# A change to a kernel

A Trainium2 kernel in raw Bass. Each change is traced through the code before it is run; then its result is given, and at the end why.

## The inputs

From the reference program:

~~~python
kernel_name = 'mk_adaln_attn_ffn_d1_seqx_r8_e28fe4'
~~~

The reference program's inputs, by name, type and shape:

~~~text
x: float32 [8, 128, 512]
itok_B_3_7: int32 [8]
itok_B_0_23: int32 [8]
L0_cond_weight: float32 [8, 512, 512]
L0_attn_wq: float32 [512, 512]
L0_attn_wk: float32 [128, 512]
L0_attn_wv: float32 [128, 512]
L0_attn_wo: float32 [512, 512]
L0_cond2_W: float32 [512, 512]
L0_cond2_b: float32 [512]
L0_cond2_lora_As: float32 [32, 512, 16]
L0_cond2_lora_Bs: float32 [32, 16, 512]
L0_ffn_gate_q: int32 [1376, 512]
L0_ffn_gate_scale: float32 [1376]
L0_ffn_gate_A: float32 [512, 32]
L0_ffn_gate_B: float32 [32, 1376]
L0_ffn_up_q: int32 [1376, 512]
L0_ffn_up_scale: float32 [1376]
L0_ffn_up_A: float32 [512, 32]
L0_ffn_up_B: float32 [32, 1376]
L0_ffn_down_q: int32 [512, 1376]
L0_ffn_down_scale: float32 [512]
L0_ffn_down_A: float32 [1376, 32]
L0_ffn_down_B: float32 [32, 512]
~~~

## The kernel

This version passes the check below. Parts that the changes do not touch are left out, as marked.

~~~python
from contextlib import ExitStack
import concourse.bass as bass
from concourse import mybir
ALU = mybir.AluOpType
ACT = mybir.ActivationFunctionType
AX_X = mybir.AxisListType.X
F32 = mybir.dt.float32
F32R = mybir.dt.float32r
BF16 = mybir.dt.bfloat16
I32 = mybir.dt.int32
P = 128
H = 512
KB = H // P
B, S = 8, 128
HALVES = 2
NB = B // HALVES
T = NB * S
NH, NKV, HD = 32, 8, 16
GROUPS = NH // NKV
PAIRS = NKV // 2
QK_SCALE = HD ** -0.5
ADAPTERS, SLOTS, R2 = 8, 32, 16
R = 32
I_TILES = 11
IP = I_TILES * P
PROJ = 6
Q_ZERO, Q_STEP, LR_SCALE, LORA_SCALE = 7.5, 0.005, 0.02, 2.0
D_CHUNKS = (I_TILES + 1) // 2
W_CHUNKS = I_TILES + D_CHUNKS
U_CHUNKS = W_CHUNKS - I_TILES % 2
PROJ_BANK = (4, 5, 6, 7, 0, 2)
ROT = 1 + GROUPS
ST_BANK = (6, 7, 3)
LATE = D_CHUNKS - 3
LEAD = 10
ON = NB - 1 + GROUPS
ST_ORDER = [0, 2, 4, 6, 1, 3, 5, 7]
MASKED = -1e30
WARM = (8, 12, 12, 3, 2, 10)
def adaln_attn_ffn(nc, xT, ids, cond_w, proj_w, wo_w, c2_w, c2_b, c2_A, c2_B, gu_q, dn_q, scales,
                   gA, uA, gB, uB, dA, dB, rope_tab, causal, eye, key_rows, head_cols, out):
    with ExitStack() as ctx:
        def sb(name, shape, dt):
            return ctx.enter_context(nc.sbuf_tensor(name, shape, dt))
        def sem(name):
            return ctx.enter_context(nc.semaphore(name))
        bank = [ctx.enter_context(nc.psum_tensor(f"bank{k}", [P, T], F32)) for k in range(8)]
# ... lines 48 to 53 left out
        headsel = sb("headsel", [NH, NKV, P], F32R)
# ... lines 55 to 58 left out
        keyrow = sb("keyrow", [P, 4], F32)
        headcol = sb("headcol", [NH, GROUPS], F32)
        headrow = sb("headrow", [NH, NKV], F32)
        ones2 = sb("ones2", [P, 2, 32], F32)
        scale = sb("scale", [P, 2 * I_TILES + KB], F32)
        bias2 = sb("bias2", [P, KB], F32)
        ids_sb = sb("ids_sb", [1, 2 * B], I32)
        xres = sb("xres", [P, KB, T], F32)
        stage = sb("stage", [P, 4, 1024], F32)
        wf = sb("wf", [P, 2, 1024], F32R)
        vpad = sb("vpad", [P, NB, NKV, 32], F32)
        slots = sb("slots", [P, 8, T], F32)
        nrm = sb("nrm", [P, 2, T], F32)
        shift = sb("shift", [NH, GROUPS, S], F32R)
        mx = sb("mx", [P, 2, NKV, GROUPS], F32)
        loraA = sb("loraA", [P, NB, KB, R2], F32)
        loraB = sb("loraB", [P, H], F32)
        lorah = sb("lorah", [P, T], F32)
        xc = sb("xc", [P, 2, KB, T], F32R)
        with nc.sbuf_tensor("rawp", [P, KB, PROJ * P], F32) as raw_proj:
            pass
        arena = sb("arena", [P, 3 * 4096], F32R)
        att = xc
        qq = arena[:, 0:4096].rearrange("p (t j n) -> p t j n", t=2, j=GROUPS)
        x1 = arena[:, 0:4096].rearrange("p (a k n) -> p a k n", a=2, k=KB)
        km = arena[:, 4096:12288].rearrange("p (a g n) -> p a g n", a=2, g=NKV)
        xb = arena[:, 4096:8192].rearrange("p (a k n) -> p a k n", a=2, k=KB)
        w2 = arena[:, 8192:12288].rearrange("p (a k n) -> p a k n", a=2, k=KB)
        z = arena[:, 11264:12288].rearrange("p (w n) -> p w n", w=2)
        xcf = xc[:, :, :, :].rearrange("p a k n -> p (a k n)")
        stage_flat = stage[:, :, :].rearrange("p a n -> p (a n)")
        slots_flat = slots[:, :, :].rearrange("p a n -> p (a n)")
# ... lines 91 to 94 left out
        raw_dB = stage_flat[:, 2048 + IP:2048 + IP + H]
        raw_dA = stage_flat[:, 2048 + IP:2048 + IP + I_TILES * R].rearrange("p (n r) -> p n r", r=R)
        raw_guA = stage_flat[:, 2048:3072].rearrange("p (w k c r) -> p w k c r", w=2, k=KB, c=4)
        U_SLOT = (2, 3, 6, 7)
        R_SLOT = (2, 4, 5, 6, 7)
        kdup = (slots[:, 3, :], nrm[:, 1, :])
        def hid(n, part):
            if n < 4:
                return xcf[:, 1024 * n + 512 * part:1024 * n + 512 * part + 512]
            at = (1024 * (n - 4) if n < 8 else 8192 + 1024 * (n - 8)) + 512 * part
            return arena[:, at:at + 512]
        def f(ap):
            return ap.bitcast(F32)
        def wi(m):
            return (m + 2) % 4
        wi_uses = [len([m for m in range(W_CHUNKS) if wi(m) == s]) for s in range(4)]
        def wait_convert(eng, i, m):
            s = wi(m)
            eng.wait_ge(s_wi[s], 16 * (i * wi_uses[s] + m // 4 + 1))
            if 2 <= m < I_TILES + 2:
                eng.wait_ge(s_gu, i * I_TILES + m - 1)
            elif m >= I_TILES + 2:
                eng.wait_ge(s_dn, i * D_CHUNKS + m - I_TILES - 1)
# ... lines 118 to 124 left out
        s_condb = sem("s_condb")
        s_w2raw = sem("s_w2raw")
# ... lines 127 to 141 left out
        s_const = sem("s_const")
        s_projhi = sem("s_projhi")
        s_cond = sem("s_cond")
        s_xchi = sem("s_xchi")
        s_rope = sem("s_rope")
        s_kdup = [sem(f"s_kdup{n}") for n in range(2)]
        s_kmhi = sem("s_kmhi")
        s_ksin = sem("s_ksin")
        s_krope = sem("s_krope")
        s_projlo = sem("s_projlo")
        s_qhi = sem("s_qhi")
        s_proj = sem("s_proj")
        s_vT = sem("s_vT")
        s_on = sem("s_on")
        s_ahi = sem("s_ahi")
        s_ST = sem("s_ST")
# ... lines 158 to 171 left out
        s_alo = sem("s_alo")
        s_p = sem("s_p")
        s_x1lo = sem("s_x1lo")
        s_init = sem("s_init")
        s_headrow = sem("s_headrow")
        s_xclo = sem("s_xclo")
        s_kmlo = sem("s_kmlo")
        s_qlo = sem("s_qlo")
        s_S = sem("s_S")
        s_max = sem("s_max")
        s_mT = sem("s_mT")
        s_shift = sem("s_shift")
        s_rec = sem("s_rec")
# ... lines 185 to 195 left out
        s_dno = sem("s_dno")
        block = ctx.enter_context(nc.Block())
        @block.sync
        def _(sp):
            def load_adapter(i, b):
                a = sp.value_load(ids_sb[0:1, i * NB + b:i * NB + b + 1], min_val=0, max_val=ADAPTERS - 1)
                sp.dma_start(adapter[b], cond_w[bass.ds(a, 1)].rearrange("a p n -> p (a n)")).then_inc(s_wc[b], 16)
            def load_x(i):
                for b in range(NB):
                    sp.dma_start(xres[:, :, S * b:S * b + S], xT[i, :, :, S * b:S * b + S]).then_inc(s_x[b], 16)
# ... lines 206 to 208 left out
            for i in range(HALVES):
                if i == 0:
                    for b in range(NB):
                        load_adapter(0, b)
                    for k in range(KB):
                        sp.dma_start(raw_proj[:, k, :], proj_w[:, PROJ * P * k:PROJ * P * (k + 1)]).then_inc(s_rawp[k], 16)
                sp.wait_ge(s_condb, i * (NB - 1) + 1)
                sp.dma_start(stage_flat[:, 0:2048], c2_w).then_inc(s_w2raw, 16)
                if i == 0:
                    sp.wait_ge(s_condb, 2)
                    sp.dma_start(stage_flat[:, 2048:4096], wo_w).then_inc(s_raw[0], 16)
                sp.wait_ge(s_krope, i + 1)
                for t in range(2):
                    for r in range(2):
                        sp.dma_start(kdup[t][64 * r:64 * r + 64, :],
                                     slots[64 * t:64 * t + 64, 2, :]).then_inc(s_kdup[t], 16)
                if i:
                    sp.wait_ge(s_c2, i * KB)
                sp.wait_ge(s_zeros, 4)
                for b in range(NB):
                    a = sp.value_load(ids_sb[0:1, B + i * NB + b:B + i * NB + b + 1], min_val=0, max_val=SLOTS - 1)
                    sp.dma_start(loraA[:, b, :, :].rearrange("p k r -> p (k r)"),
                                 c2_A[bass.ds(a, 1)].rearrange("a p n -> p (a n)")).then_inc(s_la, 16)
                    sp.dma_start(loraB[32 * b:32 * b + R2, :],
                                 c2_B[bass.ds(a, 1)].rearrange("a r n -> r (a n)")).then_inc(s_lb, 16)
                if i == 0:
                    for r, parts in enumerate([[(0, gB), (IP, dB)], [(0, uB), (IP, dA)], [(0, gA), (512, uA)]]):
                        sp.wait_ge(s_reshi, (1, 3, 7)[r])
                        sp.wait_ge(s_reslo, (1, 3, 5)[r])
                        for at, src in parts:
                            sp.dma_start(stage_flat[:, 2048 + at:2048 + at + src.shape[1]],
                                         src).then_inc(s_raw[r + 1], 16)
                    sp.wait_ge(s_reshi, 8)
                    sp.wait_ge(s_reslo, 6)
                for m in range(W_CHUNKS):
                    s = wi(m)
                    if m < 2:
                        sp.wait_ge(s_condb, i * (NB - 1) + 2)
                    elif m < 4:
                        sp.wait_ge(s_w2lo, i * KB + KB)
# ... lines 249 to 264 left out
                for k in range(KB):
                    sp.wait_ge(s_y, i * KB + k + 1)
                    sp.dma_start(out[i, :, k], slots[:, k, :]).then_inc(s_out[i], 16)
                if i + 1 < HALVES:
                    sp.wait_ge(s_out[i], KB * 16)
# ... lines 270 to 273 left out
        def _(act):
            for dst, src in ((rope[:, :, :], rope_tab), (maskq[:, :], causal), (eyef[:, :], eye),
                             (keyrow[:, :], key_rows), (headcol[:, :], head_cols), (scale[:, :], scales),
                             (bias2[:, :], c2_b)):
                act.dma_start(dst, src).then_inc(s_const, 16)
            def project_hi(k):
                act.wait_ge(s_rawp[k], 16)
                nc.scalar.activation(projw[:, 0, k, :], raw_proj[:, k, :], ACT.Copy).then_inc(s_projhi, 1)
            def resident_hi(r):
                act.wait_ge(s_raw[r], 16 if r == 0 else 32)
                if r == 0:
                    nc.scalar.activation(wow[:, 0, :, :], raw_wo, ACT.Copy).then_inc(s_reshi, 1)
                elif r == 1:
                    nc.scalar.activation(guB[:, 0, :], raw_B, ACT.Copy).then_inc(s_reshi, 1)
                    nc.scalar.activation(dnB[:, :], raw_dB, ACT.Copy).then_inc(s_reshi, 1)
                elif r == 2:
                    nc.scalar.activation(guB[:, 1, :], raw_B, ACT.Copy).then_inc(s_reshi, 1)
                    for c in (0, 1, 3):
                        nc.scalar.activation(dnA[:, :, c, :], raw_dA, ACT.Copy).then_inc(s_reshi, 1)
                else:
                    nc.scalar.activation(guA[:, :, :, :, :], raw_guA, ACT.Copy).then_inc(s_reshi, 1)
            for i in range(HALVES):
                if i == 0:
                    project_hi(0)
                for k in range(KB):
                    act.wait_ge(s_cond, i * KB + k + 1)
                    nc.scalar.activation(xc[:, 0, k, :], bank[k][:, :], ACT.Copy).then_inc(s_xchi, 1)
                if i == 0:
                    for k in range(1, KB):
                        project_hi(k)
                    act.wait_ge(s_const, 16 * 7)
                def k_hi(t):
                    act.wait_ge(s_kdup[t], 32 * (i + 1))
                    for g in range(4):
                        nc.scalar.activation(km[:, 0, 4 * t + g, :], kdup[t], ACT.Copy,
                                             scale=keyrow[:, g:g + 1]).then_inc(s_kmhi, 1)
                def q_hi(j):
                    act.wait_ge(s_rope, i * GROUPS + j + 1)
                    if i == 0 and j == 0:
                        act.wait_ge(s_projlo, KB)
                    nc.scalar.activation(qq[0:64, 0, j, :], slots[0:64, 4 + j, :], ACT.Copy).then_inc(s_qhi, 1)
                    nc.scalar.activation(qq[64:128, 1, j, :], slots[64:128, 4 + j, :], ACT.Copy).then_inc(s_qhi, 1)
                k_hi(0)
                q_hi(0)
                k_hi(1)
                act.wait_ge(s_proj, i * PROJ + PROJ)
                nc.scalar.activation(nrm[:, 0, :], bank[PROJ_BANK[-1]][:, :], ACT.Copy).then_inc(s_vT, 1)
                for j in range(1, GROUPS):
                    q_hi(j)
                def attention_hi(b):
                    act.wait_ge(s_on, i * ON + b + 1)
                    nc.scalar.activation(att[:, 0, :, S * b:S * b + S],
                                         nrm[:, b % 2, :].rearrange("p (j n) -> p j n", j=GROUPS),
                                         ACT.Copy).then_inc(s_ahi, 1)
                for b in range(NB):
                    for n in range(NKV):
                        act.wait_ge(s_ST, i * 32 + 8 * b + n + 1)
                        if b:
                            act.wait_ge(s_pused, i * 8 + 2 * b - (1 if n < 4 else 0))
                        nc.scalar.activation(slots[:, n, :], bank[ST_BANK[(8 * b + n) % 3]][:, :], ACT.Exp,
                                             scale=QK_SCALE).then_inc(s_exp, 1)
                    if b:
                        attention_hi(b - 1)
# ... lines 337 to 339 left out
                for j in range(GROUPS):
                    act.wait_ge(s_on, i * ON + b + j + 1)
                    nc.scalar.activation(att[:, 0, j, S * b:S * b + S], nrm[:, b % 2, S * j:S * j + S],
                                         ACT.Copy).then_inc(s_ahi, 1)
                act.wait_ge(s_w2raw, i * 16 + 16)
                for k in range(KB):
                    nc.scalar.activation(w2[:, 0, k, :], raw_w2[:, k, :], ACT.Copy).then_inc(s_w2hi, 1)
                for k in range(KB):
                    act.wait_ge(s_x1, i * KB + k + 1)
                    nc.scalar.activation(x1[:, 0, k, :], xres[:, k, :], ACT.Copy).then_inc(s_x1hi, 1)
                if i == 0:
                    resident_hi(3)
                def convert(m):
                    if m == W_CHUNKS - 1 and I_TILES % 2:
                        return
                    wait_convert(act, i, m)
                    nc.scalar.activation(wf[:, m % 2, 512:1024], stage[:, wi(m), 512:1024].bitcast(I32), ACT.Copy,
                                         bias=-Q_ZERO).then_inc(s_wfu, 1)
                for k in range(KB):
                    act.wait_ge(s_c2, i * KB + k + 1)
                    nc.scalar.activation(xb[:, 0, k, :], bank[k][:, :], ACT.Identity,
                                         bias=bias2[:, k:k + 1]).then_inc(s_xbhi, 1)
                convert(0)
                convert(1)
                def tanh(n):
                    act.wait_ge(s_g, i * I_TILES + n + 1)
                    nc.scalar.activation(slots[:, 4 + n % 2, :], slots[:, n % 2, :], ACT.Tanh,
                                         scale=0.5).then_inc(s_th, 1)
                def hidden_hi(n):
                    act.wait_ge(s_h, i * I_TILES + n + 1)
                    nc.scalar.activation(hid(n, 0), slots[:, U_SLOT[n % 4], :], ACT.Copy).then_inc(s_hhi, 1)
# ... lines 371 to 392 left out
        def _(pool):
# ... lines 394 to 396 left out
            nc.gpsimd.memset(loraB[:, :], 0.0).then_inc(s_zeros, 1)
            pool.wait_ge(s_zeros, 4)
            nc.gpsimd.memset(ones2[:, 0, 0:16], 1.0).then_inc(s_zeros, 1)
            nc.gpsimd.memset(ones2[:, 1, 16:32], 1.0).then_inc(s_zeros, 1)
            pool.wait_ge(s_const, 16 * 7)
            def resident_lo(r):
                sub = nc.gpsimd.tensor_tensor
                pool.wait_ge(s_reshi, (1, 3, 7, 8)[r])
                if r == 0:
                    sub(wow[:, 1, :, :], raw_wo, f(wow[:, 0, :, :]), ALU.subtract).then_inc(s_reslo, 1)
                elif r == 1:
                    pool.wait_ge(s_alo, 1)
                    sub(guB[96:128, 0, :], raw_B[96:128], f(guB[96:128, 0, :]), ALU.subtract).then_inc(s_reslo, 1)
                    sub(dnB[96:128, :], raw_dB[96:128], f(dnB[96:128, :]), ALU.subtract).then_inc(s_reslo, 1)
                    pool.wait_ge(s_reslo, 3)
                elif r == 2:
                    pool.wait_ge(s_alo, 2)
                    sub(guB[96:128, 1, :], raw_B[96:128], f(guB[96:128, 1, :]), ALU.subtract).then_inc(s_reslo, 1)
                    pool.wait_ge(s_reslo, 4)
                    sub(dnA[:, :, 2, :], raw_dA, f(dnA[:, :, 0, :]), ALU.subtract).then_inc(s_reslo, 1)
                else:
                    sub(guA[:, :, :, 2, :], raw_guA[:, :, :, 2, :], f(guA[:, :, :, 0, :]), ALU.subtract).then_inc(s_reslo, 1)
            for i in range(HALVES):
                def rotate(t):
                    x, sw = slots[:, R_SLOT[t], :], slots[:, t % 2, :]
                    pool.wait_ge(s_sw, i * ROT + t + 1)
                    sw3 = sw.rearrange("p (b n) -> p b n", b=NB)
                    sin = rope[:, 1:2, :].broadcast_to([P, NB, S])
                    nc.gpsimd.tensor_tensor(sw3, sw3, sin, ALU.mult).then_inc(s_sin, 1)
                    pool.wait_ge(s_sin, i * GROUPS + t)
                    pool.wait_ge(s_cos, i * ROT + t + 1)
                    nc.gpsimd.tensor_tensor(x, x, sw, ALU.add).then_inc(s_rope, 1)
                for t in range(1, ROT):
                    rotate(t)
                def attention_lo(b):
                    pool.wait_ge(s_ahi, i * ON + b + 1)
                    nc.gpsimd.tensor_tensor(att[:, 1, :, S * b:S * b + S],
                                            nrm[:, b % 2, :].rearrange("p (j n) -> p j n", j=GROUPS),
                                            f(att[:, 0, :, S * b:S * b + S]), ALU.subtract).then_inc(s_alo, 1)
                for b in range(NB):
                    for n in range(NKV):
                        pool.wait_ge(s_exp, i * 32 + 8 * b + n + 1)
                        p = slots[:, n, :].rearrange("p (j q) -> p j q", j=GROUPS)
                        nc.gpsimd.affine_select(out=p, in_=p, compare_op=ALU.is_ge, fill=0.0, base=0,
# ... lines 441 to 447 left out
                for j in range(GROUPS):
                    pool.wait_ge(s_ahi, i * ON + b + j + 1)
                    nc.gpsimd.tensor_tensor(att[:, 1, j, S * b:S * b + S], nrm[:, b % 2, S * j:S * j + S],
                                            f(att[:, 0, j, S * b:S * b + S]), ALU.subtract).then_inc(s_alo, 1)
                for k in range(KB):
                    pool.wait_ge(s_w2hi, i * KB + k + 1)
                    nc.gpsimd.tensor_tensor(w2[:, 1, k, :], raw_w2[:, k, :], f(w2[:, 0, k, :]),
                                            ALU.subtract).then_inc(s_w2lo, 1)
                for k in range(KB):
                    pool.wait_ge(s_x1hi, i * KB + k + 1)
                    nc.gpsimd.tensor_tensor(x1[:, 1, k, :], xres[:, k, :], f(x1[:, 0, k, :]),
                                            ALU.subtract).then_inc(s_x1lo, 1)
                if i == 0:
                    resident_lo(3)
                for n in range(I_TILES):
                    pool.wait_ge(s_hhi, i * I_TILES + n + 1)
                    nc.gpsimd.tensor_tensor(hid(n, 1), slots[:, U_SLOT[n % 4], :], f(hid(n, 0)),
                                            ALU.subtract).then_inc(s_hlo, 1)
        @block.vector
        def _(dve):
            dve.wait_ge(s_const, 16 * 7)
            nc.vector.tensor_scalar(scale[:, :], scale[:, :], Q_STEP, None, ALU.mult).then_inc(s_init, 1)
            nc.vector.tensor_copy(eyeb[:, :], eyef[:, :]).then_inc(s_init, 1)
            nc.vector.tensor_reduce(headrow[:, :], eyef[0:NH, 0:NH].rearrange("h (g j) -> h g j", j=GROUPS),
                                    AX_X, ALU.max).then_inc(s_headrow, 1)
            dve.wait_ge(s_headrow, 1)
            nc.vector.tensor_copy(headsel[:, :, :], headrow[:, :].rearrange("h (g o) -> h g o", o=1)
                                  .broadcast_to([NH, NKV, P])).then_inc(s_init, 1)
            def project_lo(k):
                dve.wait_ge(s_projhi, k + 1)
                nc.vector.tensor_tensor(projw[:, 1, k, :], raw_proj[:, k, :], f(projw[:, 0, k, :]),
                                        ALU.subtract).then_inc(s_projlo, 1)
            for i in range(HALVES):
                if i == 0:
                    project_lo(0)
                for k in range(KB):
                    dve.wait_ge(s_xchi, i * KB + k + 1)
                    nc.vector.tensor_tensor(xc[:, 1, k, :], bank[k][:, :], f(xc[:, 0, k, :]),
                                            ALU.subtract).then_inc(s_xclo, 1)
                if i == 0:
                    for k in range(1, KB):
                        project_lo(k)
                def rotate(t):
                    ps = bank[PROJ_BANK[t]]
                    dve.wait_ge(s_proj, i * PROJ + t + 1)
                    if t == 2:
                        dve.wait_ge(s_krope, i + 1)
                    if t >= 3:
                        dve.wait_ge(s_rope, i * GROUPS + t - 2)
                    nc.vector.stream_shuffle(slots[:, t % 2, :], ps[:, :],
                                             [16 * (p // 16) + (p + 8) % 16 for p in range(32)]).then_inc(s_sw, 1)
                    cos = rope[:, 0:1, :].broadcast_to([P, NB, S])
                    nc.vector.tensor_tensor(slots[:, R_SLOT[t], :].rearrange("p (b n) -> p b n", b=NB),
                                            ps[:, :].rearrange("p (b n) -> p b n", b=NB), cos,
                                            ALU.mult).then_inc(s_cos, 1)
                def rotate_k():
                    x, sw = slots[:, R_SLOT[0], :], slots[:, 0, :]
                    sw3 = sw.rearrange("p (b n) -> p b n", b=NB)
                    dve.wait_ge(s_sw, i * ROT + 1)
                    nc.vector.tensor_tensor(sw3, sw3, rope[:, 1:2, :].broadcast_to([P, NB, S]),
                                            ALU.mult).then_inc(s_ksin, 1)
                    dve.wait_ge(s_ksin, i + 1)
                    dve.wait_ge(s_cos, i * ROT + 1)
                    nc.vector.tensor_tensor(x, x, sw, ALU.add).then_inc(s_krope, 1)
                def k_lo(g):
                    t = g // 4
                    dve.wait_ge(s_kmhi, i * 8 + g + 1)
                    nc.vector.scalar_tensor_tensor(out=km[:, 1, g, :], in0=kdup[t], scalar=keyrow[:, g % 4:g % 4 + 1],
                                                   in1=f(km[:, 0, g, :]), op0=ALU.mult,
                                                   op1=ALU.subtract).then_inc(s_kmlo, 1)
                def q_lo(j):
                    dve.wait_ge(s_qhi, i * 8 + 2 * j + 2)
                    nc.vector.tensor_tensor(qq[64:128, 0, j, :], slots[0:64, 4 + j, :], f(qq[0:64, 0, j, :]),
                                            ALU.subtract).then_inc(s_qlo, 1)
                    nc.vector.tensor_tensor(qq[0:64, 1, j, :], slots[64:128, 4 + j, :], f(qq[64:128, 1, j, :]),
                                            ALU.subtract).then_inc(s_qlo, 1)
                def maxima(s):
                    b, j, t = s // 8, s % 8 // 2, s % 2
                    dve.wait_ge(s_S, i * 32 + s + 1)
                    nc.vector.tensor_reduce(mx[:, b % 2, 4 * t:4 * t + 4, j],
                                            bank[4 + s % 2][:, :].rearrange("p (g k) -> p g k", g=4),
                                            AX_X, ALU.max).then_inc(s_max, 1)
                def store_shift(b):
                    dve.wait_ge(s_mT, i * NB + b + 1)
                    if b:
                        dve.wait_ge(s_ST, i * 32 + 8 * b)
                    mt = bank[2][0:NH, 0:S].rearrange("h (o q) -> h o q", o=1).broadcast_to([NH, GROUPS, S])
                    sel = headcol[:, :].rearrange("h (j o) -> h j o", o=1).broadcast_to([NH, GROUPS, S])
                    nc.vector.tensor_tensor(shift[:, :, :], mt, sel, ALU.mult).then_inc(s_shift, 1)
                def reciprocal(b, j):
                    if j == 0:
                        dve.wait_ge(s_pused, i * 8 + 2 * b + 2)
                        if b >= 2:
                            dve.wait_ge(s_alo, i * ON + b - 1)
                    nc.vector.reciprocal(nrm[:, b % 2, S * j:S * j + S], bank[1][:, S * j:S * j + S]).then_inc(s_rec, 1)
                def normalise(b):
                    dve.wait_ge(s_rec, i * 16 + 4 * b + 4)
                    nc.vector.tensor_tensor(nrm[:, b % 2, :], bank[0][:, :], nrm[:, b % 2, :],
                                            ALU.mult).then_inc(s_on, 1)
                rotate(0)
                rotate_k()
                for t in range(1, ROT):
                    rotate(t)
                q_lo(0)
                for j in range(1, GROUPS):
                    q_lo(j)
                    maxima(2 * j - 2)
                    maxima(2 * j - 1)
                maxima(6)
                maxima(7)
                for g in range(4):
                    k_lo(g)
                store_shift(0)
                for g in range(4, NKV):
                    k_lo(g)
                dve.wait_ge(s_vtr, i + 1)
                vt = bank[3][:, :].rearrange("p (b m c d) -> p b m c d", b=NB, m=PAIRS, c=2)
                vp = vpad[:, :, :, :].rearrange("p b (m c) n -> p b m c n", c=2)
                for c in range(2):
                    nc.vector.tensor_copy(vp[:, :, :, c, 16 * c:16 * c + 16], vt[:, :, :, c, :]).then_inc(s_v, 1)
                for s in range(8, 32):
# ... lines 569 to 582 left out
                for j in range(GROUPS):
                    reciprocal(b, j)
                    dve.wait_ge(s_rec, i * 16 + 4 * b + j + 1)
                    nc.vector.tensor_tensor(nrm[:, b % 2, S * j:S * j + S], bank[0][:, S * j:S * j + S],
                                            nrm[:, b % 2, S * j:S * j + S], ALU.mult).then_inc(s_on, 1)
                for k in range(KB):
                    dve.wait_ge(s_wo, i * KB + k + 1)
                    nc.vector.tensor_tensor(xres[:, k, :], bank[4 + k][:, :], xres[:, k, :],
                                            ALU.add).then_inc(s_x1, 1)
                for b in range(NB):
                    dve.wait_ge(s_lh, i * NB + b + 1)
                    nc.vector.tensor_scalar(lorah[32 * b:32 * b + R2, S * b:S * b + S],
                                            bank[4][32 * b:32 * b + R2, 0:S], LORA_SCALE, None,
                                            ALU.mult).then_inc(s_lhs, 1)
                for k in range(KB):
                    dve.wait_ge(s_xbhi, i * KB + k + 1)
                    nc.vector.scalar_tensor_tensor(out=xb[:, 1, k, :], in0=bank[k][:, :], scalar=bias2[:, k:k + 1],
                                                   in1=f(xb[:, 0, k, :]), op0=ALU.add,
                                                   op1=ALU.subtract).then_inc(s_xblo, 1)
                def low_rank(k, w, ps):
                    dve.wait_ge(s_zp, i * 3 + k + 1)
                    nc.vector.tensor_copy(z[:, w, :], ps[:, :]).then_inc(s_zhi, 1)
                    dve.wait_ge(s_zhi, i * 3 + k + 1)
                    nc.vector.tensor_tensor(z[R:2 * R, w, :], ps[R:2 * R, :], f(z[R:2 * R, w, :]),
                                            ALU.subtract).then_inc(s_z, 1)
                def convert(m):
                    wait_convert(dve, i, m)
                    nc.vector.tensor_scalar(wf[:, m % 2, 0:512], stage[:, wi(m), 0:512].bitcast(I32), -Q_ZERO, None,
                                            ALU.add).then_inc(s_wf, 1)
                def hidden(n):
                    g, u, th = slots[:, n % 2, :], slots[:, U_SLOT[n % 4], :], slots[:, 4 + n % 2, :]
                    dve.wait_ge(s_th, i * I_TILES + n + 1)
                    nc.vector.scalar_tensor_tensor(out=th, in0=th, scalar=1.0, in1=g, op0=ALU.add,
                                                   op1=ALU.mult).then_inc(s_h1, 1)
                    dve.wait_ge(s_h1, i * I_TILES + n + 1)
                    dve.wait_ge(s_u, i * I_TILES + n + 1)
                    nc.vector.scalar_tensor_tensor(out=u, in0=th, scalar=0.5, in1=u, op0=ALU.mult,
                                                   op1=ALU.mult).then_inc(s_h, 1)
# ... lines 621 to 653 left out
        def _(pe):
            mm = nc.tensor.matmul
            def split3(ps, whi, wlo, xhi, xlo, start, stop):
                mm(ps, whi, xhi, start=start, stop=False)
                mm(ps, whi, xlo, start=False, stop=False)
                return mm(ps, wlo, xhi, start=False, stop=stop)
            def keep_warm(n, k):
                for _ in range(n):
                    mm(bank[k][:, :], eyeb[:, :], maskq[:, :], start=True, stop=True)
            pe.wait_ge(s_init, 3)
            keep_warm(WARM[0], 0)
            for i in range(HALVES):
# ... lines 666 to 668 left out
                for b in range(NB):
# ... lines 670 to 678 left out
                    if b < NB - 1:
                        last.then_inc(s_condb, 1)
                def project(t, k):
                    last = split3(bank[PROJ_BANK[t]][:, :], projw[:, 0, k, P * t:P * t + P],
                                  projw[:, 1, k, P * t:P * t + P], xc[:, 0, k, :], xc[:, 1, k, :],
                                  k == 0, k == KB - 1)
                    if k == KB - 1:
                        last.then_inc(s_proj, 1)
# ... lines 687 to 692 left out
                    for t in range(2):
                        project(t, k)
                def scores(s):
                    b, j, t = s // 8, s % 8 // 2, s % 2
                    ps = bank[4 + s % 2]
                    if b == 0:
                        pe.wait_ge(s_kmhi, i * 8 + 4 * t + 4)
                        pe.wait_ge(s_qlo, i * 8 + 2 * j + 2)
                    if s >= 2:
                        pe.wait_ge(s_max, i * 32 + s - 1)
                    else:
                        pe.wait_ge(s_cos, i * ROT + 2)
                    mm(ps[:, :], eyeb[:, :], maskq[:, :], start=True, stop=False)
                    mm(ps[:, :], qq[:, t, j, S * b:S * b + S], km[:, 0, 4 * t:4 * t + 4, S * b:S * b + S],
                       start=False, stop=True).then_inc(s_S, 1)
                def turn_max(b):
                    pe.wait_ge(s_max, i * 32 + 8 * b + 8)
                    if b:
                        pe.wait_ge(s_shift, i * NB + b)
                    nc.tensor.transpose(bank[2][0:NH, 0:S], mx[:, b % 2, :, :].rearrange("p g j -> p (g j)"),
                                        eyef[:, :]).then_inc(s_mT, 1)
                def scores_turned(s):
                    b, g = s // 8, ST_ORDER[s % 8]
                    ps = bank[ST_BANK[s % 3]]
                    if b == 0:
                        pe.wait_ge(s_kmlo, i * 8 + g + 1)
                    if s == 2:
                        pe.wait_ge(s_v, i * 2 + 2)
                    if s % 8 == 0:
                        pe.wait_ge(s_shift, i * NB + b + 1)
                    if s >= 3:
                        pe.wait_ge(s_exp, i * 32 + s - 2)
                    q = qq[:, g // 4, :, S * b:S * b + S]
                    mm(ps[:, :], km[:, 0, g, S * b:S * b + S], q, start=True, stop=False)
                    mm(ps[:, :], km[:, 1, g, S * b:S * b + S], q, start=False, stop=False)
                    mm(ps[:, :], headsel[:, g, :], shift[:, :, :].rearrange("h j q -> h (j q)"),
                       start=False, stop=True).then_inc(s_ST, 1)
                def values(b, c):
                    if c == 0 and b:
                        pe.wait_ge(s_on, i * ON + b)
                    pe.wait_ge(s_p, i * 32 + 8 * b + 4 * c + 4)
                    for m in range(PAIRS):
                        mm(bank[0][32 * m:32 * m + 32, :], vpad[:, b, 2 * m + c, :], slots[:, 4 * c + m, :],
                           start=(c == 0), stop=(c == 1), tile_position=(0, 32 * m))
                    for m in range(PAIRS):
                        last = mm(bank[1][32 * m:32 * m + 32, :], ones2[:, c, :], slots[:, 4 * c + m, :],
                                  start=(c == 0), stop=(c == 1), tile_position=(0, 32 * m))
                    last.then_inc(s_pused, 1)
# ... lines 741 to 851 left out
def kernel(**inputs):
# ... lines 853 to 857 left out
    def blocks(w):
        return w.reshape(-1, P, w.shape[1]).transpose(1, 0, 2).reshape(P, -1)
    def pad(w, axis):
        n = IP - w.shape[axis]
        return np.pad(w, [(0, n if d == axis else 0) for d in range(w.ndim)])
# ... lines 863 to 885 left out
    arrays["gA"] = blocks(np.tile(a["L0_ffn_gate_A"], (1, 4)))
    arrays["uA"] = blocks(np.tile(a["L0_ffn_up_A"], (1, 4)))
    arrays["gB"] = np.tile(pad(a["L0_ffn_gate_B"], 1), (4, 1))
    arrays["uB"] = np.tile(pad(a["L0_ffn_up_B"], 1), (4, 1))
    arrays["dA"] = blocks(pad(a["L0_ffn_down_A"], 0))
    arrays["dB"] = np.tile(a["L0_ffn_down_B"], (4, 1))
# ... lines 892 to 894 left out
    arrays["rope_tab"] = np.tile(np.stack([np.cos(angle), np.sin(angle) * sign], 1), (P // HD, 1, 1)).astype(np.float32)
    q, k = np.arange(S)[:, None], np.arange(S)[None, :]
    arrays["causal"] = np.tile(np.where(k <= q, 0.0, MASKED), (1, NB)).astype(ml_dtypes.bfloat16)
# ... lines 898 to 902 left out
    for name, v in arrays.items():
        v = np.ascontiguousarray(v)
        ins[f"in_{name}_dram"] = v
        aps[name] = nc.dram_tensor(f"in_{name}_dram", v.shape, mybir.dt.from_np(v.dtype), kind="ExternalInput").ap()
    out = nc.dram_tensor("out_0_dram", (HALVES, P, KB, T), F32, kind="ExternalOutput").ap()
# ... lines 908 to 912 left out
~~~

## The check

Each version is built for the chip and then run in the instruction-level simulator with its race detector on. The run must end, and the outputs must be finite and agree with the reference within bounds. A version can fail by a data race, a semaphore race, a deadlock, NaN or inf, wrong values, a read of memory that it has not written, or a refusal by the build. The simulator fills memory that was never written with NaN and refuses most reads of bytes that still belong to an earlier tile.

## Change 1, to the kernel above

~~~diff
--- before.py
+++ after.py
@@ -64,12 +64,14 @@
         bias2 = sb("bias2", [P, KB], F32)
         ids_sb = sb("ids_sb", [1, 2 * B], I32)
         xres = sb("xres", [P, KB, T], F32)
+        with nc.sbuf_tensor("qlm0", [P, GROUPS, T], F32R) as qlm0:
+            pass
         stage = sb("stage", [P, 4, 1024], F32)
         wf = sb("wf", [P, 2, 1024], F32R)
         vpad = sb("vpad", [P, NB, NKV, 32], F32)
         slots = sb("slots", [P, 8, T], F32)
         nrm = sb("nrm", [P, 2, T], F32)
-        shift = sb("shift", [NH, GROUPS, S], F32R)
+        khi = sb("khi", [P, 2, T], F32R)
         mx = sb("mx", [P, 2, NKV, GROUPS], F32)
         loraA = sb("loraA", [P, NB, KB, R2], F32)
         loraB = sb("loraB", [P, H], F32)
@@ -79,9 +81,10 @@
             pass
         arena = sb("arena", [P, 3 * 4096], F32R)
         att = xc
-        qq = arena[:, 0:4096].rearrange("p (t j n) -> p t j n", t=2, j=GROUPS)
+        qhh = arena[:, 0:4096].rearrange("p (t j n) -> p t j n", t=2, j=GROUPS)
         x1 = arena[:, 0:4096].rearrange("p (a k n) -> p a k n", a=2, k=KB)
-        km = arena[:, 4096:12288].rearrange("p (a g n) -> p a g n", a=2, g=NKV)
+        khl = arena[:, 4096:8192].rearrange("p (g n) -> p g n", g=NKV)
+        ksel = arena[:, 8192:12288].rearrange("p (g n) -> p g n", g=NKV)
         xb = arena[:, 4096:8192].rearrange("p (a k n) -> p a k n", a=2, k=KB)
         w2 = arena[:, 8192:12288].rearrange("p (a k n) -> p a k n", a=2, k=KB)
         z = arena[:, 11264:12288].rearrange("p (w n) -> p w n", w=2)
@@ -98,6 +101,7 @@
         U_SLOT = (2, 3, 6, 7)
         R_SLOT = (2, 4, 5, 6, 7)
         kdup = (slots[:, 3, :], nrm[:, 1, :])
+        qlm = (qlm0[:, :, :], wf[:, :, :].rearrange("p a n -> p (a n)").rearrange("p (j n) -> p j n", j=GROUPS))
         def hid(n, part):
             if n < 4:
                 return xcf[:, 1024 * n + 512 * part:1024 * n + 512 * part + 512]
@@ -145,7 +149,9 @@
         s_xchi = sem("s_xchi")
         s_rope = sem("s_rope")
         s_kdup = [sem(f"s_kdup{n}") for n in range(2)]
-        s_kmhi = sem("s_kmhi")
+        s_km = sem("s_km")
+        s_sel = sem("s_sel")
+        s_ksel = [sem(f"s_ksel{n}") for n in range(2)]
         s_ksin = sem("s_ksin")
         s_krope = sem("s_krope")
         s_projlo = sem("s_projlo")
@@ -175,7 +181,8 @@
         s_init = sem("s_init")
         s_headrow = sem("s_headrow")
         s_xclo = sem("s_xclo")
-        s_kmlo = sem("s_kmlo")
+        s_khi = sem("s_khi")
+        s_klo = sem("s_klo")
         s_qlo = sem("s_qlo")
         s_S = sem("s_S")
         s_max = sem("s_max")
@@ -212,8 +219,6 @@
                         load_adapter(0, b)
                     for k in range(KB):
                         sp.dma_start(raw_proj[:, k, :], proj_w[:, PROJ * P * k:PROJ * P * (k + 1)]).then_inc(s_rawp[k], 16)
-                sp.wait_ge(s_condb, i * (NB - 1) + 1)
-                sp.dma_start(stage_flat[:, 0:2048], c2_w).then_inc(s_w2raw, 16)
                 if i == 0:
                     sp.wait_ge(s_condb, 2)
                     sp.dma_start(stage_flat[:, 2048:4096], wo_w).then_inc(s_raw[0], 16)
@@ -231,13 +236,19 @@
                                  c2_A[bass.ds(a, 1)].rearrange("a p n -> p (a n)")).then_inc(s_la, 16)
                     sp.dma_start(loraB[32 * b:32 * b + R2, :],
                                  c2_B[bass.ds(a, 1)].rearrange("a r n -> r (a n)")).then_inc(s_lb, 16)
-                if i == 0:
+                def load_w2():
+                    sp.wait_ge(s_ST, (i + 1) * 8 * NB)
+                    sp.dma_start(stage_flat[:, 0:2048], c2_w).then_inc(s_w2raw, 16)
+                if i:
+                    load_w2()
+                else:
                     for r, parts in enumerate([[(0, gB), (IP, dB)], [(0, uB), (IP, dA)], [(0, gA), (512, uA)]]):
                         sp.wait_ge(s_reshi, (1, 3, 7)[r])
                         sp.wait_ge(s_reslo, (1, 3, 5)[r])
                         for at, src in parts:
                             sp.dma_start(stage_flat[:, 2048 + at:2048 + at + src.shape[1]],
                                          src).then_inc(s_raw[r + 1], 16)
+                    load_w2()
                     sp.wait_ge(s_reshi, 8)
                     sp.wait_ge(s_reslo, 6)
                 for m in range(W_CHUNKS):
@@ -304,18 +315,25 @@
                     act.wait_ge(s_const, 16 * 7)
                 def k_hi(t):
                     act.wait_ge(s_kdup[t], 32 * (i + 1))
+                    nc.scalar.activation(khi[64:128, t, :], kdup[t][64:128, :], ACT.Copy).then_inc(s_khi, 1)
+                def k_masked(t):
+                    act.wait_ge(s_klo, i * 2 + t + 1)
                     for g in range(4):
-                        nc.scalar.activation(km[:, 0, 4 * t + g, :], kdup[t], ACT.Copy,
-                                             scale=keyrow[:, g:g + 1]).then_inc(s_kmhi, 1)
+                        nc.scalar.activation(khl[:, 4 * t + g, :], kdup[t], ACT.Copy,
+                                             scale=keyrow[:, g:g + 1]).then_inc(s_km, 1)
                 def q_hi(j):
                     act.wait_ge(s_rope, i * GROUPS + j + 1)
                     if i == 0 and j == 0:
                         act.wait_ge(s_projlo, KB)
-                    nc.scalar.activation(qq[0:64, 0, j, :], slots[0:64, 4 + j, :], ACT.Copy).then_inc(s_qhi, 1)
-                    nc.scalar.activation(qq[64:128, 1, j, :], slots[64:128, 4 + j, :], ACT.Copy).then_inc(s_qhi, 1)
+                    for t in range(2):
+                        for r in (t, 1 - t):
+                            nc.scalar.activation(qhh[64 * r:64 * r + 64, t, j, :], slots[64 * t:64 * t + 64, 4 + j, :],
+                                                 ACT.Copy).then_inc(s_qhi, 1)
                 k_hi(0)
+                k_hi(1)
+                k_masked(0)
                 q_hi(0)
-                k_hi(1)
+                k_masked(1)
                 act.wait_ge(s_proj, i * PROJ + PROJ)
                 nc.scalar.activation(nrm[:, 0, :], bank[PROJ_BANK[-1]][:, :], ACT.Copy).then_inc(s_vT, 1)
                 for j in range(1, GROUPS):
@@ -426,8 +444,16 @@
                     pool.wait_ge(s_sin, i * GROUPS + t)
                     pool.wait_ge(s_cos, i * ROT + t + 1)
                     nc.gpsimd.tensor_tensor(x, x, sw, ALU.add).then_inc(s_rope, 1)
+                pool.wait_ge(s_init, 3)
+                if i:
+                    pool.wait_ge(s_dno, i * KB)
+                for b in range(NB):
+                    pool.dma_start(ksel[64:64 + NH, :, S * b:S * b + S], headsel[:, :, :]).then_inc(s_sel, 16)
                 for t in range(1, ROT):
                     rotate(t)
+                for t in range(2):
+                    pool.wait_ge(s_km, i * 8 + 4 * t + 4)
+                    pool.dma_start(ksel[0:64, 4 * t:4 * t + 4, :], khl[0:64, 4 * t:4 * t + 4, :]).then_inc(s_ksel[t], 16)
                 def attention_lo(b):
                     pool.wait_ge(s_ahi, i * ON + b + 1)
                     nc.gpsimd.tensor_tensor(att[:, 1, :, S * b:S * b + S],
@@ -509,18 +535,15 @@
                     dve.wait_ge(s_ksin, i + 1)
                     dve.wait_ge(s_cos, i * ROT + 1)
                     nc.vector.tensor_tensor(x, x, sw, ALU.add).then_inc(s_krope, 1)
-                def k_lo(g):
-                    t = g // 4
-                    dve.wait_ge(s_kmhi, i * 8 + g + 1)
-                    nc.vector.scalar_tensor_tensor(out=km[:, 1, g, :], in0=kdup[t], scalar=keyrow[:, g % 4:g % 4 + 1],
-                                                   in1=f(km[:, 0, g, :]), op0=ALU.mult,
-                                                   op1=ALU.subtract).then_inc(s_kmlo, 1)
+                def k_lo(t):
+                    dve.wait_ge(s_khi, i * 2 + t + 1)
+                    nc.vector.tensor_tensor(kdup[t][64:128, :], kdup[t][64:128, :], f(khi[64:128, t, :]),
+                                            ALU.subtract).then_inc(s_klo, 1)
                 def q_lo(j):
-                    dve.wait_ge(s_qhi, i * 8 + 2 * j + 2)
-                    nc.vector.tensor_tensor(qq[64:128, 0, j, :], slots[0:64, 4 + j, :], f(qq[0:64, 0, j, :]),
-                                            ALU.subtract).then_inc(s_qlo, 1)
-                    nc.vector.tensor_tensor(qq[0:64, 1, j, :], slots[64:128, 4 + j, :], f(qq[64:128, 1, j, :]),
-                                            ALU.subtract).then_inc(s_qlo, 1)
+                    dve.wait_ge(s_qhi, i * 16 + 4 * j + 3)
+                    for t in range(2):
+                        nc.vector.tensor_tensor(qlm[t][0:64, j, :], slots[64 * t:64 * t + 64, 4 + j, :],
+                                                f(qhh[64 * t:64 * t + 64, t, j, :]), ALU.subtract).then_inc(s_qlo, 1)
                 def maxima(s):
                     b, j, t = s // 8, s % 8 // 2, s % 2
                     dve.wait_ge(s_S, i * 32 + s + 1)
@@ -529,11 +552,11 @@
                                             AX_X, ALU.max).then_inc(s_max, 1)
                 def store_shift(b):
                     dve.wait_ge(s_mT, i * NB + b + 1)
-                    if b:
-                        dve.wait_ge(s_ST, i * 32 + 8 * b)
                     mt = bank[2][0:NH, 0:S].rearrange("h (o q) -> h o q", o=1).broadcast_to([NH, GROUPS, S])
                     sel = headcol[:, :].rearrange("h (j o) -> h j o", o=1).broadcast_to([NH, GROUPS, S])
-                    nc.vector.tensor_tensor(shift[:, :, :], mt, sel, ALU.mult).then_inc(s_shift, 1)
+                    for t in range(2):
+                        nc.vector.tensor_tensor(qlm[t][64:64 + NH, :, S * b:S * b + S], mt, sel,
+                                                ALU.mult).then_inc(s_shift, 1)
                 def reciprocal(b, j):
                     if j == 0:
                         dve.wait_ge(s_pused, i * 8 + 2 * b + 2)
@@ -546,20 +569,25 @@
                                             ALU.mult).then_inc(s_on, 1)
                 rotate(0)
                 rotate_k()
-                for t in range(1, ROT):
-                    rotate(t)
+                rotate(1)
+                rotate(2)
+                k_lo(0)
+                k_lo(1)
+                rotate(3)
+                rotate(4)
                 q_lo(0)
-                for j in range(1, GROUPS):
-                    q_lo(j)
-                    maxima(2 * j - 2)
-                    maxima(2 * j - 1)
+                maxima(0)
+                maxima(1)
+                q_lo(1)
+                maxima(2)
+                maxima(3)
+                q_lo(2)
+                maxima(4)
+                maxima(5)
                 maxima(6)
                 maxima(7)
-                for g in range(4):
-                    k_lo(g)
+                q_lo(3)
                 store_shift(0)
-                for g in range(4, NKV):
-                    k_lo(g)
                 dve.wait_ge(s_vtr, i + 1)
                 vt = bank[3][:, :].rearrange("p (b m c d) -> p b m c d", b=NB, m=PAIRS, c=2)
                 vp = vpad[:, :, :, :].rearrange("p b (m c) n -> p b m c n", c=2)
@@ -696,36 +724,37 @@
                     b, j, t = s // 8, s % 8 // 2, s % 2
                     ps = bank[4 + s % 2]
                     if b == 0:
-                        pe.wait_ge(s_kmhi, i * 8 + 4 * t + 4)
-                        pe.wait_ge(s_qlo, i * 8 + 2 * j + 2)
+                        pe.wait_ge(s_km, i * 8 + 4 * t + 4)
+                        pe.wait_ge(s_qhi, i * 16 + 4 * j + 2 * t + 2)
                     if s >= 2:
                         pe.wait_ge(s_max, i * 32 + s - 1)
                     else:
                         pe.wait_ge(s_cos, i * ROT + 2)
                     mm(ps[:, :], eyeb[:, :], maskq[:, :], start=True, stop=False)
-                    mm(ps[:, :], qq[:, t, j, S * b:S * b + S], km[:, 0, 4 * t:4 * t + 4, S * b:S * b + S],
+                    mm(ps[:, :], qhh[:, t, j, S * b:S * b + S], khl[:, 4 * t:4 * t + 4, S * b:S * b + S],
                        start=False, stop=True).then_inc(s_S, 1)
                 def turn_max(b):
                     pe.wait_ge(s_max, i * 32 + 8 * b + 8)
                     if b:
-                        pe.wait_ge(s_shift, i * NB + b)
+                        pe.wait_ge(s_shift, 2 * (i * NB + b))
                     nc.tensor.transpose(bank[2][0:NH, 0:S], mx[:, b % 2, :, :].rearrange("p g j -> p (g j)"),
                                         eyef[:, :]).then_inc(s_mT, 1)
                 def scores_turned(s):
                     b, g = s // 8, ST_ORDER[s % 8]
                     ps = bank[ST_BANK[s % 3]]
                     if b == 0:
-                        pe.wait_ge(s_kmlo, i * 8 + g + 1)
+                        pe.wait_ge(s_ksel[g // 4], i * 16 + 16)
+                        pe.wait_ge(s_sel, (i + 1) * 16 * NB)
+                        pe.wait_ge(s_qlo, i * 8 + 8)
                     if s == 2:
                         pe.wait_ge(s_v, i * 2 + 2)
                     if s % 8 == 0:
-                        pe.wait_ge(s_shift, i * NB + b + 1)
+                        pe.wait_ge(s_shift, 2 * (i * NB + b + 1))
                     if s >= 3:
                         pe.wait_ge(s_exp, i * 32 + s - 2)
-                    q = qq[:, g // 4, :, S * b:S * b + S]
-                    mm(ps[:, :], km[:, 0, g, S * b:S * b + S], q, start=True, stop=False)
-                    mm(ps[:, :], km[:, 1, g, S * b:S * b + S], q, start=False, stop=False)
-                    mm(ps[:, :], headsel[:, g, :], shift[:, :, :].rearrange("h j q -> h (j q)"),
+                    tokens = slice(S * b, S * b + S)
+                    mm(ps[:, :], khl[:, g, tokens], qhh[:, g // 4, :, tokens], start=True, stop=False)
+                    mm(ps[:, :], ksel[0:64 + NH, g, tokens], qlm[g // 4][0:64 + NH, :, tokens],
                        start=False, stop=True).then_inc(s_ST, 1)
                 def values(b, c):
                     if c == 0 and b:
~~~

### Trace

1. The diff, in order.
   - `qlm0` (8 KiB/partition) is opened and closed before `stage`. `shift` (2 KiB) goes and `khi` (4 KiB) comes.
   - Arena views become `qhh` 0:4096, `khl` 4096:8192 and `ksel` 8192:12288. `qlm[1]` views `wf`.
   - Semaphores `s_km`, `s_sel`, `s_ksel`, `s_khi` and `s_klo` replace `s_kmhi` and `s_kmlo`.
   - SP: the `c2_w` load moves behind `s_ST >= (i+1)*32`, and its `s_condb` wait goes.
   - ACT: `k_hi`, `k_masked`, and four copies per `q_hi`.
   - Pool: four `headsel` DMAs into `ksel[64:96]`, two `khl` DMAs into `ksel[0:64]`.
   - DVE: in-place `k_lo`, `q_lo` into `qlm`, doubled `store_shift`, new order.
   - PE: `scores`, `turn_max` and `scores_turned` get new operands and counts; three matmuls become two.

2. Algebra. `khl` rows 0:64 hold rounded masked K. Rows 64:128 hold masked `kdup - khi`, because `k_masked(t)` waits `s_klo >= 2i+t+1`. Both halves of `qhh` hold q high. The first product is (khi+klo)·qhi. The second, K=96, is khi·qlo plus `headsel`·shift. Only the low-low term is lost. The maximum is now taken over (khi+klo)·qhi, but it is a per-query shift used alike above and below the division. Numerically sound.

3. Does `qlm0` have bytes of its own? It is released before `stage` opens, the idiom of `rawp` and `arena`. So it covers `stage_flat[:, 0:2048]`, where c2 weights land. `load_w2` waits `s_ST >= 32` (i=0) or 64 (i=1), the last `scores_turned` of the half, so no PE read of `qlm0` remains. ACT waits `s_w2raw`, 16 then 32. Chunks m=2,3 use stage 0,1 behind `s_w2lo`; chunks 0,1 use stage 2,3. Resident weights start at 2048.

4. Before `q_lo`, who uses stage 0:2048? The old wait `s_condb >= 1` suggests an adapter there; its definition is left out. `q_lo` follows `s_qhi`, `s_rope`, `s_proj`, and PE projects after all conditioning matmuls. For i=1 the same chain also follows the FFN of half 0, which consumed every chunk. Ordered.

5. `qlm[1]` is `wf`, 2048 values, 4×512. Does a convert overwrite it early? Printed converts stand after the `s_xbhi`/`s_c2` waits, and c2 matmuls follow attention on PE. Matmuls complete in program order according to the Trainium skill's tensor-engine page. Half 1's `q_lo` follows half 1's projections, behind all `wf` reads.

6. `q_hi` counts. For j=0: 1 (t0,r0), 2 (t0,r1), 3 (t1,r1), 4 (t1,r0). `q_lo` waits 3 and reads t0,r0 and t1,r1: both present. `scores` waits `4j+2t+2`, that is 2 for t=0 and 4 for t=1. At i=1, j=3 the waits are 16+12+3=31 and up to 32. Right. The two SBUF inputs of each `q_lo` start at the same partition 64t, so the vector page's quadrant hazard is absent.

7. K path. SP fills `kdup[t]` with two DMAs, and ACT waits 32(i+1), both in full. `khi[64:128]` is written, `s_khi` rises, and DVE subtracts in place with both inputs at partition 64. `k_masked` reads after that. Cycle? ACT needs `k_lo(0)`, which needs DVE `rotate(2)`, which needs `s_proj` and `s_krope`, neither waiting for later ACT work. `rotate(3)` needs `s_rope >= 1`, from Pool `rotate(1)`. No cycle. `rotate(1)` and `rotate(2)` write slots 1, 4, 0 and 5, never slot 3.

8. Is `ksel` free when Pool writes it? i=0: `rawp` covers arena 0:3072 only. The adapter views are left out; if one lay above arena 8192, the i=0 DMA, gated only by `s_zeros >= 4`, `s_init >= 3` and `s_const`, would race. Old gates (`s_condb` 1 and 2 before the two stage halves) point to stage for two of them, and `slots_flat` has no printed use, but the lines cannot be read. i=1: `hid(8..10)` and `z` fill 8192:12288, and Pool waits `s_dno >= 4`; its increments are left out, but KB per half fits `s_y`. PE work up to the down tiles completes first.

9. Pool DMA legality. The destination is float32r; the Trainium skill's DMA page says such a destination always casts and needs GpSimd, which is the issuer. Slices start at partitions 64 and 0, with partition as dim 0. `headsel` [32,8,128] matches `ksel[64:96,:,128]`. No DMA touches PSUM.

10. DMA semaphores. Four `s_sel` DMAs are in flight; PE waits 64 then 128, the full total, so no partial count misleads. Each `s_ksel[t]` has one DMA per half, with waits 16 and 32. Half 1 starts only after PE passed half 0's waits. Pool waits `s_km` 4, 8, 12, 16 before reading `khl`. `xb` overwrites `khl` only after c2, which PE reaches after `s_ksel`.

11. `store_shift`. The removed `s_ST` wait protected one shared `shift`. Now each b writes columns 128b:128b+128 of both `qlm`, disjoint from columns being read. Counts: 2 per b; `scores_turned` waits 2, 4, 6, 8, then up to 16, and `turn_max(b)` waits `2(4i+b)` before overwriting bank 2. Inputs are one PSUM and one SBUF, legal for VectorE. Output at partition 64 spans 32.

12. Second matmul reads `ksel[0:96]` and `qlm[0:96]`. Rows 0:64 come from `s_ksel` and `s_qlo >= 8(i+1)`, rows 64:96 from `s_sel` and `s_shift`. All written. N is 512, one bank. ST banks 6 and 7: their rotate reads precede `s_qlo` on DVE.

13. DVE order. `maxima(6)` and `(7)` precede `q_lo(3)`; `scores(6)` needs only `s_qhi`. `q_lo(3)` needs ACT, which does not wait for maxima. `store_shift(0)` then needs `s_mT`, from `s_max >= 8`. No loop. Exp writes slots 4..7 after `s_ST`, which is after `s_qlo`, so `q_lo` has read them.

14. SP deadlock? Half 0: residents need `s_alo` 1 and 2 and `s_reshi` 7, all from attention; `load_w2` then precedes the `s_reshi >= 8` wait, whose producer `resident_hi(3)` sits behind `s_w2raw`. The order is right. Attention needs nothing later from SP.

15. Space: visible growth is 2 KiB and the total cannot be formed, since several allocations are left out.

16. Weighing. No fault appears in the printed lines. The riskiest access is the early `ksel` DMA, closed at i=1 by `s_dno` and at i=0 only if no adapter lies in that arena part. Next is `qlm0` over `stage`, closed by `s_ST >= (i+1)*32`. The forecast is a pass.

Verdict before the run: it passes the check (chance of passing: 82 in 100).

### Result

The version passed the check.

## Why change 1 passed

A near version failed with a data race:

~~~text
RaceCondition: Single-core race (core 0)
WRITE(arena) without proper synchronization with prior op READ(arena) which is PE instruction #158, but this WRITE is only synchronized with PE instructions through #132.
Prior Instruction I-2337 :  PE Matmult out=[dt.float32@bank4_set:[[512, 128], [1, 512]]] in=[dt.float32r@arena_set+4096:[[12288, 128], [512, 4], [1, 128]], dt.float32r@arena_set:[[12288, 128], [1, 128]]] start_tensor_calc=False stop_tensor_calc=True tile_size=(128, 128) tile_position=(0, 0)  update:S[s_S]++1
[cut]
~~~

From that version to this one:

~~~diff
--- before.py
+++ after.py
@@ -65,4 +65,6 @@
         ids_sb = sb("ids_sb", [1, 2 * B], I32)
         xres = sb("xres", [P, KB, T], F32)
+        with nc.sbuf_tensor("qlm0", [P, GROUPS, T], F32R) as qlm0:
+            pass
         stage = sb("stage", [P, 4, 1024], F32)
         wf = sb("wf", [P, 2, 1024], F32R)
@@ -100,6 +102,5 @@
         R_SLOT = (2, 4, 5, 6, 7)
         kdup = (slots[:, 3, :], nrm[:, 1, :])
-        qlm = (arena[:, 0:2048].rearrange("p (j n) -> p j n", j=GROUPS),
-               wf[:, :, :].rearrange("p a n -> p (a n)").rearrange("p (j n) -> p j n", j=GROUPS))
+        qlm = (qlm0[:, :, :], wf[:, :, :].rearrange("p a n -> p (a n)").rearrange("p (j n) -> p j n", j=GROUPS))
         def hid(n, part):
             if n < 4:
~~~

The easiest place to break was the home of `qlm[0]`. The near version took it from `arena[:, 0:2048]`, the same bytes as `qhh[:, 0, :, :]`.

This change frees `scores` of its `s_qlo` wait: it now waits for `s_km`, `s_qhi` and a bank gate (`s_cos` or `s_max`), and no DVE line of the half waits for `s_S` before `q_lo(0)`. The message names the prior read: a PE matmul into bank4 that reads `arena_set+4096` (`khl`) and `arena_set` (`qhh` for t=0, j=0, b=0) and updates `s_S`, which is `scores(0)`. The write to `arena` was ordered with PE only through #132, while the read is #158. The writer is cut off; it is likely `q_lo(0)` for t=0.

This version opens `qlm0` just before `stage` and frees it at once. By code it therefore lies on `stage_flat[:, 0:2048]`, clear of the arena. `scores` reads only `qhh` and `khl` besides the mask operands, so `q_lo` may run beside it.

The new overlap is with the c2 weights. `load_w2` waits `sp.wait_ge(s_ST, (i + 1) * 8 * NB)`, that is 32 and then 64, after the half's last read of `qlm0`. Chunks for stage slots 0 and 1 (m=2, 3) wait on `s_w2lo`.

The rule, from the message and the check, is that a write must be ordered after another engine's earlier read of the same bytes.

The trace in hindsight. Step 3 decided it: it placed `qlm0` over `stage_flat[:, 0:2048]` and closed the c2 load with `s_ST` at 32 and 64. Steps 6 and 13 add the counts of `s_qhi` and the order of `q_lo` and `maxima`. The trace did not spell out that `scores` can still be reading `qhh` while `q_lo` writes, which is what separate bytes make harmless. One statement in step 13 is too narrow: `scores(6)` does not need only `s_qhi`, since it also waits for `s_km` and for `s_max >= i * 32 + 5`. Those come from earlier ACT copies and from `maxima(4)`, which precedes `maxima(6)` on DVE, so its conclusion of no loop stands.

Steps 4 and 8 rested on left-out lines: the adapters' place and the `s_dno` increments. Step 14 leaned on unprinted calls of `resident_hi`, and step 15 could form no space total. The pass settles these for the simulator and build; no chip run is shown.

To carry over. When a change lets a reader start earlier and adds a scratch operand through a view, check that the scratch shares no bytes with what that reader may still be reading, and that the next load into the scratch's new home waits for its last reader.
